# A change to a kernel

A Trainium2 kernel in raw Bass. Each change is traced through the code before it is run; then its result is given, and at the end why.

## The inputs

The reference program's inputs, by name, type and shape:

~~~text
x: float32 [2, 32, 512]
ctx_4096: float32 [2, 512, 512]
mask_1x1xSxS2_ff0: float32 [1, 1, 32, 512]
L0_xattn_x1_scale: float32 [1]
L0_xattn_x1_zp: float32 [1]
L0_xattn_x2_scale: float32 [1]
L0_xattn_x2_zp: float32 [1]
L0_attn_w_q: float32 [512, 512]
L0_attn_w_k: float32 [512, 512]
L0_attn_w_v: float32 [512, 512]
L0_attn_w_o: float32 [512, 512]
L0_ffn_router_w: float32 [512, 16]
L0_ffn_router_b: float32 [16]
L0_ffn_router_bias: float32 [16]
L0_ffn_ew1: float32 [16, 512, 128]
L0_ffn_eb1: float32 [16, 128]
L0_ffn_ew2: float32 [16, 512, 128]
L0_ffn_eb2: float32 [16, 128]
L0_ffn_ew3: float32 [16, 128, 512]
L0_ffn_eb3: float32 [16, 512]
L0_ffn_sw1: float32 [512, 256]
L0_ffn_sb1: float32 [256]
L0_ffn_sw2: float32 [512, 256]
L0_ffn_sb2: float32 [256]
L0_ffn_sw3: float32 [256, 512]
L0_ffn_sb3: float32 [512]
L1_xattn_Wq: float32 [4096, 512]
L1_xattn_Wk: float32 [1024, 512]
L1_xattn_Wv: float32 [1024, 512]
L1_xattn_Wo: float32 [512, 4096]
L1_xattn_q_norm_w: float32 [128]
L1_xattn_k_norm_w: float32 [128]
L1_attn_Wq: float32 [512, 512]
L1_attn_bq: float32 [512]
L1_attn_Wk: float32 [512, 512]
L1_attn_bk: float32 [512]
L1_attn_Wv: float32 [512, 512]
L1_attn_bv: float32 [512]
L1_attn_Wo: float32 [512, 512]
L1_attn_bo: float32 [512]
L1_ffn_W: float32 [512, 512]
L1_ffn_b: float32 [512]
L1_ffn_A: float32 [64, 512]
L1_ffn_B: float32 [512, 64]
L1_ffn_gate_w: float32 [4, 512]
L1_ffn_gate_b: float32 [4]
~~~

## The kernel

This version passes the check below. Parts that the changes do not touch are left out, as marked.

~~~python
from contextlib import ExitStack
import numpy as np
import concourse.bass as bass
from concourse import mybir
F32 = mybir.dt.float32
F32R = mybir.dt.float32r
BF16 = mybir.dt.bfloat16
ALU = mybir.AluOpType
ACT = mybir.ActivationFunctionType
AX_X = mybir.AxisListType.X
P = 128
B, S, D = 2, 32, 512
T = B * S
CTX = 512
KC = D // P
NH, DK = 32, 16
DV = DK + 1
HPC = P // DK
E, INTER, GROUPS = 16, 128, 4
H, KVH, HD = 32, 8, 128
GH = H // KVH
LN_EPS = 1e-5
BIG = 1e30
RANKS = (8, 16, 32, 64)
THRESH4 = 4 * float(np.float32(0.001))
MAGIC = 1.5 * 2.0 ** 23
QMID = 128.0
C_ID, C_HM, C_T16, C_T4 = 0, 128, 136, 392
C_QW, C_KW, C_RB, C_RBIAS, C_GB, C_Q = 408, 409, 410, 426, 442, 446
C_N = 450
FB_EB, FB_SB, FB_SB3, FB_N = 0, 2048, 2304, 2816
L_AG, L_BT, L_ROWS, L_QKB, L_N = 0, 272, 784, 2320, 2832
SLOT = 2048
SLOTS = 5
(I_WK, I_WQ, I_WV, I_WO, I_W1A, I_W2A, I_SH, I_W1B, I_W2B, I_W3, I_SW3, I_XQ, I_XO) = (
    0, 1, 2, 3, 4, 6, 8, 9, 11, 13, 17, 18, 26)
ITEMS = 34
FILL = [("start", 4), ("start2", 4), ("start3", 4), ("quant", 4), ("quant2", 8), ("mix", 8), ("ln1", 1), ("heads", 3), ("soft1", 6), ("pv1", 3),
        ("ln2", 9), ("ln2b", 1), ("route", 0), ("ffn1", 2), ("ffn2", 0), ("ffn3", 3), ("ffn4", 2), ("ln3", 5), ("ln3b", 1), ("q0", 5), ("rest", 51), ("last", 4)]
WARM = [("first", 14), ("norm4", 11), ("turn4", 3), ("soft2", 8), ("pv2", 1), ("lo", 3), ("move", 2), ("norm5", 11), ("turn5", 3), ("rank", 2)]
UNITS, TILES = 32, 8
KUNITS = 16
K_FIRST = TILES
FILL_TO = {}
_n = 0
for _name, _k in FILL:
    FILL_TO[_name] = (_n, _n + _k)
    _n += _k
assert _n == 4 * UNITS
SEMS = """
x_in cst_in fb_in rw_in ctx_in0 ctx_in1 raw_in0 raw_in1 raw_in2 raw_in3 raw_in4 raw_in5 raw_in6 raw_in7
raw_in8 raw_in9 raw_in10 raw_in11 raw_in12 raw_in13 raw_in14 mask_in
late_in l1w_in0 l1w_in1 l1w_in2 l1w_in3 l1w_in4 out_done
slot0 slot1 slot2 slot3 slot4 item_used high_done low_done
warm_ready dve_step const_ready scal_ready
var_ready rstd_ready xn_ready xnT_psum xT_ready
xq_ready xqT_psum xqT_ready ctx_aff q2_ready mix_done x_new
hk_ready hq_ready hkT_psum hqT_psum kbd_ready qT_sb vbd_zero vbd_ready s_done s_shift e_done pt_ready o_done ot_ready
router_done lg_ready re_done gate_ready gateT_psum gateT_ready
silu_in silu_done h_ready hT_psum hT_ready
qsq_done qms_ready rq_ready qn_ready qnT_psum qTx_ready
kv_unit_done kraw_ready kms_ready kms_eps rk_ready kn_ready kT_psum kT_ready v_ready
# ... lines 63 to 67 left out
def build(nc, x_d, cst_d, fb_d, rw_d, ctx_d, kv_d, items_d, mask_d, late_d, l1w_d, out_d):
    with ExitStack() as ctx:
        def sb(name, shape, dt=F32):
            return ctx.enter_context(nc.sbuf_tensor(name, shape, dt))
        s = {name: ctx.enter_context(nc.semaphore(name)) for name in SEMS}
        ring = sb("ring", [P, SLOTS, SLOT])
        with nc.sbuf_tensor("cts", [P, 2, B, SLOT], F32R) as cts, nc.sbuf_tensor("wsp", [P, 2, 2, SLOT], F32R) as wsp:
            pass
        lastw = sb("lastw", [P, 8, SLOT])
        kT = sb("kT", [P, KVH, B, CTX])
        V = sb("V", [P, 2, TILES, 512])
        r1 = sb("r1", [P, FB_N])
        r2 = sb("r2", [P, 3072])
        x = sb("x", [T, D])
        xn = sb("xn", [T, D])
        xT = sb("xT", [P, KC, T])
        cst = sb("cst", [P, C_N])
        ksq = sb("ksq", [P, 512])
        kn = sb("kn", [P, 3, 512])
        nmask = kn[:, 2, :]
        sc = sb("sc", [P, 260])
        ps = ctx.enter_context(nc.psum_tensor("ps", [P, 8, 512], F32))
        ctxn = V[:, 1]
        q2 = ring[:, SLOTS - 1, :].bitcast(BF16).rearrange("p (g n) -> p g n", n=512)
# ... lines 92 to 98 left out
        PIECES = [(("c", 0), 0, 512)] + [(("w", 0), 512 * kc, 512) for kc in range(KC)]
# ... lines 100 to 102 left out
        ACT_SPLIT_AFTER = {2: (8, 9, 10, 11), 4: (12,), 13: (13,), 18: (14,)}
        DVE_SPLIT_AFTER = {6: (12,), 13: (13,), 18: (14,)}
        l1w = [lastw[:, i, :].rearrange("p (k n) -> p k n", k=KC) for i in range(5)]
        otx = lastw[:, 5, :].rearrange("p (h t) -> p h t", t=T)
        late = lastw[:, 6:8, :].rearrange("p a n -> p (a n)")[:, 0:L_N]
# ... lines 108 to 133 left out
        lp, at = r2[:, 2048:2560], r2[:, 2560:3072]
        of = lastw[:, 5, 0:256].rearrange("p (i t) -> p i t", i=4)
        xm, xmT = lastw[0:T, 5, 256:320], lastw[0:T, 5, 320:384]
        SBANKS = (6, 0, 1)
        QPARTS = [(n, 8 * j, 8 * j + 8) for j, n in enumerate((3, 4, 5, 6))]
        KPARTS = [(7, 0, 8), (0, 8, 16), (1, 16, 24), (2, 24, 28), (3, 28, 32)]
        ident = cst[:, C_ID:C_ID + P]
        hmask = cst[:, C_HM:C_HM + HPC]
        st6, mv = sc[0:T, 0:6], sc[0:T, 6:8]
        ve, rstd = sc[0:T, 8:9], sc[0:T, 9:10]
        nhalf = sc[:, 10:14]
        r1s, r2s, off1, off2, sss, rsum, row = (sc[:, 14:15], sc[:, 15:16], sc[:, 16:17], sc[:, 17:18], sc[:, 18:19],
                                                sc[0:T, 19:20], sc[0:T, 20:21])
        rstd2 = sc[:, 9:10]
        nw = sc[:, 22:23]
        mx, sm, rc = sc[:, 24:40], sc[:, 40:56], sc[:, 56:72]
        kms = [sc[:, 80 + 4 * i:84 + 4 * i] for i in range(2)]
        rk = [sc[:, 88 + 4 * i:92 + 4 * i] for i in range(2)]
        lg, re, score, gate = sc[:, 96:112], sc[:, 112:128], sc[:, 128:144], sc[:, 144:160]
        gsel = sc[:, 160:168]
        gm, g4, pen4, rz = sc[:, 168:172], sc[:, 172:176], sc[:, 176:180], sc[:, 180:184]
        ms = sc[:, 184:200]
        pmx, psm, prc = sc[:, 200:216], sc[:, 216:232], sc[:, 232:248]
        ge, gsc = sc[0:T, 248:252], sc[0:T, 252:256]
        rw_t = sb("rw_t", [P, 64])
        pairs = r2[:, 0:256].rearrange("p (i j) -> p i j", j=16)
        pairs2 = r2[:, 256:512].rearrange("p (i j) -> p i j", j=16)
        def bank(n):
            return ps[:, n, :]
        def halves(n, lo=0, w=256):
            return [ps[T * h:T * h + T, n, lo:lo + w] for h in range(2)]
        def slot(i):
            return ring[:, i % SLOTS, :]
        def key_of(u):
            return u - K_FIRST if 0 <= u - K_FIRST < KUNITS else None
        def value_of(u):
            return None if key_of(u) is not None else u if u < K_FIRST else u - KUNITS
        def turned(n):
            return key_of(n // 4 - 3) if n % 4 == 1 else None
        def ended(n0, n1):
            return [u for u in range(UNITS) if n0 <= 4 * u + 3 < n1]
        def kms_q(m):
            return sc[:, 112 + 4 * m:116 + 4 * m]
        def copy_qk(copy, eng, first):
            for dst, parts, psum, ready in ((qd, QPARTS, "qd_psum", "qd_ready"), (kd, KPARTS, "kd_psum", "kd_ready")):
                for j in range(first, len(parts), 2):
                    n, h0, h1 = parts[j]
                    eng.wait_ge(s[psum], j + 1)
                    copy(dst[:, :, h0:h1], ps[0:DK, n, 0:T * (h1 - h0)].rearrange("p (n t) -> p t n", t=T))\
                        .then_inc(s[ready], 1)
        def wait_low(eng, i):
            eng.wait_ge(s["low_done"], i + 1)
        block = ctx.enter_context(nc.Block())
        @block.sync
        def _(sp):
            def load_item(i):
                if i >= SLOTS:
                    sp.wait_ge(s["item_used"], i - SLOTS + 1)
                if i == SLOTS - 1:
                    sp.wait_ge(s["mix_done"], 1)
                sp.dma_start(slot(i), items_d[i]).then_inc(s[f"slot{i % SLOTS}"], 16)
            def load_raw(i):
                key, lo, n = PIECES[i]
                if key == ("w", 2):
                    wait_low(sp, 11)
                if key == ("w", 3):
                    sp.wait_ge(s["q2_ready"], B)
                sp.dma_start(raw[key][:, lo:lo + n], kv_d[key[1] + 2 * (key[0] == "w")][:, lo:lo + n])\
                  .then_inc(s[f"raw_in{i}"], 16)
            for i in range(8):
                load_raw(i)
            sp.dma_start(x[:, :], x_d).then_inc(s["x_in"], 16)
            sp.dma_start(cst[:, :], cst_d).then_inc(s["cst_in"], 16)
            for b in range(B):
                sp.dma_start(ctxn[:, 4 * b:4 * b + 4, :], ctx_d[:, 4 * b:4 * b + 4, :]).then_inc(s[f"ctx_in{b}"], 16)
                if b == 0:
                    for i in range(8, 12):
                        load_raw(i)
            load_raw(12)
            load_item(0)
            for i in range(1, 4):
                load_item(i)
            sp.dma_start(rw_t[:, :], rw_d).then_inc(s["rw_in"], 16)
            for i in range(4, 9):
                load_item(i)
                if i == 6:
                    load_raw(13)
                if i == 7:
                    sp.wait_ge(s["item_used"], I_WO + 1)
                    sp.dma_start(fb[:, :], fb_d).then_inc(s["fb_in"], 16)
            load_raw(14)
            for i in range(9, ITEMS - 8 + SLOTS):
                load_item(i)
            sp.wait_ge(s["kT_psum"], KUNITS)
            for g in range(4):
                sp.dma_start(nmask[S * g:S * g + S, :], mask_d).then_inc(s["mask_in"], 16)
            sp.wait_ge(s["kv_unit_done"], UNITS)
            for i in range(5):
                sp.dma_start(lastw[:, i, :], l1w_d[i]).then_inc(s[f"l1w_in{i}"], 16)
            sp.dma_start(late, late_d).then_inc(s["late_in"], 16)
            for i in range(ITEMS - 8 + SLOTS, ITEMS):
                load_item(i)
            for h in range(2):
                sp.wait_ge(s["fin_ready"], h + 1)
                sp.dma_start(out_d[:, 256 * h:256 * h + 256], x[:, 256 * h:256 * h + 256]).then_inc(s["out_done"], 16)
            sp.wait_ge(s["out_done"], 32)
        @block.tensor
        def _(pe):
            def fill(name):
                n0, n1 = FILL_TO[name]
                for n in range(n0, n1):
                    u, kc = n // 4, n % 4
                    part, tile = u // TILES, u % TILES
                    b, c = tile // 4, tile % 4
# ... lines 248 to 265 left out
                    if ki is not None:
# ... lines 267 to 271 left out
                        mm.then_inc(s["kT_psum"], 1)
            def warm(name, n, src=None):
                src = cst[:, 0:256].bitcast(BF16) if src is None else src
                for _ in range(dict(WARM)[name]):
                    pe.matmul(bank(n), src[:, 0:P], src, start=True, stop=True)
            def item(i):
                pe.wait_ge(s[f"slot{i % SLOTS}"], 16 * (i // SLOTS + 1))
            def turn_xn(n):
                pe.wait_ge(s["xn_ready"], n)
                for kc in range(KC):
                    mm = pe.transpose(ps[:, 5, T * kc:T * kc + T], xn[:, P * kc:P * kc + P], ident[0:T, 0:T])
                mm.then_inc(s["xnT_psum"], 1)
            def project(n, lhs, w, start=True, stop=True):
                for kc in range(KC):
                    for h in range(2):
                        mm = pe.matmul(halves(n)[h], lhs[:, kc, :], w[:, kc, 256 * h:256 * h + 256],
                                       start=(start and kc == 0), stop=(stop and kc == KC - 1), skip_group_check=True)
                return mm
            pe.wait_ge(s["warm_ready"], 1)
            warm("first", 7, kn[:, 0, 0:256].bitcast(BF16))
            fill("start")
# ... lines 293 to 313 left out
            fill("ln1")
            pe.wait_ge(s["xT_ready"], 1)
            for i, n in ((I_WK, 7), (I_WQ, 3)):
                item(i)
                project(n, xT, slot(i).rearrange("p (k n) -> p k n", k=KC)).then_inc(s["item_used"], 1)
            def turn_heads(src, ready, n, done):
                pe.wait_ge(s[ready], 1)
                for j in range(2):
                    mm = pe.transpose(ps[:, n, P * j:P * j + P], src[:, P * j:P * j + P], ident)
                mm.then_inc(s[done], 1)
# ... lines 324 to 357 left out
            fill("ln2b")
            pe.wait_ge(s["xT_ready"], 2)
            pe.wait_ge(s["rw_in"], 16)
            for kc in range(KC):
# ... lines 362 to 366 left out
            def expert_in(i, n):
                for a in range(2):
                    item(i + a)
                    w = slot(i + a).rearrange("p (k h n) -> p k h n", k=2, h=2)
                    for k in range(2):
                        for h in range(2):
                            mm = pe.matmul(ps[T * h:T * h + T, n, :], xT[:, 2 * a + k, :], w[:, k, h, :],
                                           start=(a == 0 and k == 0), stop=(a == 1 and k == 1))
                    mm.then_inc(s["item_used"], 1)
# ... lines 376 to 390 left out
            def turn_h(src, n, w):
                pe.wait_ge(s["h_ready"], n)
                if n == 1:
                    pe.wait_ge(s["xT_ready"], 2)
                else:
                    pe.wait_ge(s["hT_ready"], n - 1)
                for j in range(w):
                    mm = pe.transpose(ps[:, 5, P * j:P * j + P], src[:, P * j:P * j + P], ident)
                mm.then_inc(s["hT_psum"], 1)
# ... lines 400 to 421 left out
            pe.wait_ge(s["gate_ready"], 1)
            pe.transpose(ps[0:E, 7, 256:256 + T], gate[0:T, :], ident[0:T, 0:T]).then_inc(s["gateT_psum"], 1)
            w3 = slot(I_SW3)
            for e in range(2):
# ... lines 426 to 435 left out
            fill("ln3b")
            pe.wait_ge(s["xT_ready"], 3)
            def turn_q(m):
                pe.wait_ge(s["qn_ready"], m + 1)
                if m >= 1:
                    pe.wait_ge(s["qTx_ready"], 2 * m)
                for j in range(4):
                    mm = pe.transpose(ps[:, 5, P * j:P * j + P], qn[m % 2][:, P * j:P * j + P], ident)
                mm.then_inc(s["qnT_psum"], 1)
# ... lines 445 to 459 left out
            NU = KVH * B
            pe.wait_ge(s["kT_ready"], KUNITS)
            pe.wait_ge(s["qTx_ready"], 8)
            def out_heads(g):
                i = I_XO + g
                item(i)
                pe.wait_ge(s["otx_ready"], 2 * g + 2)
                w = slot(i).rearrange("p (j n) -> p j n", j=GH)
                for j in range(GH):
                    for h in range(2):
                        mm = pe.matmul(halves(7)[h], otx[:, GH * g + j, :], w[:, j, 256 * h:256 * h + 256],
                                       start=(g == 0 and j == 0), stop=(g == KVH - 1 and j == GH - 1),
                                       skip_group_check=True)
                mm.then_inc(s["item_used"], 1)
# ... lines 474 to 497 left out
                        pe.wait_ge(s["otx_ready"], u - 1)
                    for j in range(4):
                        mm = pe.matmul(ps[:, 3 + u % 2, 0:P], V[:, g // 4, 4 * b + j, HD * (g % 4):HD * (g % 4) + HD],
                                       ptb[u % 2][:, P * j:P * j + P], start=(j == 0), stop=(j == 3))
                    mm.then_inc(s["ox_done"], 1)
                if u >= 3 and u % 2 == 1:
                    out_heads(u // 2 - 1)
            out_heads(KVH - 1)
            warm("norm4", 6)
            turn_xn(4)
            warm("turn4", 6)
            pe.wait_ge(s["xT_ready"], 4)
            for n, i, done in ((0, 0, "lq_done"), (2, 2, "lv_done"), (1, 1, "lk_done")):
                pe.wait_ge(s[f"l1w_in{i}"], 16)
                project(n, xT, l1w[i]).then_inc(s[done], 1)
            for w, (src, parts, done) in enumerate(((lq, QPARTS, "qd_psum"), (lk, KPARTS, "kd_psum"))):
                pe.wait_ge(s["lqk_sb"], w + 1)
                if w == 1:
                    pe.wait_ge(s["lv_sb"], 1)
# ... lines 517 to 545 left out
            for j in range(4):
                for c in range(4):
                    src = heads_out[S * c:S * c + S, :].rearrange("p (t i j) -> p j i t", i=4, j=4)[:, j]
                    dst = ps[S * j:S * j + S, c, 0:64].rearrange("p (i t) -> p i t", i=4)
                    mm = pe.matmul(dst, ident[S * c:S * c + S, S * c:S * c + S], src, start=True, stop=True)
            mm.then_inc(s["of_psum"], 1)
            pe.wait_ge(s["l1w_in3"], 16)
            warm("move", 5)
            pe.wait_ge(s["of_ready"], 1)
            project(4, of, l1w[3]).then_inc(s["ly_done"], 1)
            warm("norm5", 0)
            turn_xn(5)
            warm("turn5", 0)
            pe.wait_ge(s["xT_ready"], 5)
            for kc in range(KC):
                mm = pe.matmul(ps[0:T, 4, 0:68], xT[:, kc, :], late[:, L_AG + 68 * kc:L_AG + 68 * kc + 68],
                               start=(kc == 0), stop=(kc == KC - 1))
            mm.then_inc(s["xa_done"], 1)
            pe.wait_ge(s["l1w_in4"], 16)
            project(3, xT, l1w[4], stop=False)
            warm("rank", 0)
            pe.wait_ge(s["xm_ready"], 1)
            pe.transpose(ps[0:T, 2, 0:T], xm, ident[0:T, 0:T]).then_inc(s["xmT_psum"], 1)
            pe.wait_ge(s["xmT_ready"], 1)
            for h in range(2):
                pe.matmul(halves(3)[h], xmT, late[0:T, L_BT + 256 * h:L_BT + 256 * h + 256],
                          start=False, stop=True, skip_group_check=True).then_inc(s["f_done"], 1)
        @block.vector
        def _(dve):
            steps = [0]
            def link(ins):
                steps[0] += 1
                ins.then_inc(s["dve_step"], 1)
                dve.wait_ge(s["dve_step"], steps[0])
            def evac(name):
                for u in ended(*FILL_TO[name]):
                    v = key_of(u - 1)
                    if v is not None:
                        dve.wait_ge(s["rk_ready"], v + 1)
                        for g in range(4):
                            cols = kn[:, v % 3, HD * g:HD * g + HD]
                            ins = dve.tensor_scalar(cols, cols, rk[v % 2][:, g:g + 1], None, ALU.mult)
                        ins.then_inc(s["kn_ready"], 1)
                    for i in DVE_SPLIT_AFTER.get(u, ()):
                        split(i)
            def split(i):
                key, lo, n = PIECES[i]
                dve.wait_ge(s["high_done"], i + 1)
                hi, low = hi_lo[key]
                dve.tensor_tensor(low[:, lo:lo + n], raw[key][:, lo:lo + n], hi[:, lo:lo + n].bitcast(F32),
                                  ALU.subtract).then_inc(s["low_done"], 1)
            def normalise(n):
                link(dve.bn_stats(st6, x[:, :]))
                link(dve.bn_aggr(mv, st6))
                dve.tensor_scalar(ve, mv[:, 1:2], LN_EPS, None, ALU.add).then_inc(s["var_ready"], 1)
                dve.wait_ge(s["rstd_ready"], n + 1)
                ins = dve.tensor_scalar(xn[:, :], x[:, :], mv[:, 0:1], rstd, ALU.subtract, ALU.mult)
                if n:
                    ins.then_inc(s["xn_ready"], 1)
                else:
                    link(ins)
            def centre(n):
                link(dve.bn_stats(st6, x[:, :]))
                link(dve.bn_aggr(mv, st6))
                dve.tensor_scalar(ve, mv[:, 1:2], LN_EPS, None, ALU.add).then_inc(s["var_ready"], 1)
                dve.tensor_scalar(xn[:, :], x[:, :], mv[:, 0:1], None, ALU.subtract).then_inc(s["xn_ready"], 1)
                dve.wait_ge(s["rstd_ready"], n + 1)
                link(dve.tensor_copy(rstd2[T:P, :], rstd))
            def add_halves(n):
                a = dve.tensor_tensor(x[:, 0:256], halves(n)[0], x[:, 0:256], ALU.add)
                link(a)
                link(dve.tensor_tensor(x[:, 256:512], halves(n)[1], x[:, 256:512], ALU.add))
            dve.memset(kn[:, 0, 0:256], 1.0).then_inc(s["warm_ready"], 1)
            dve.memset(nhalf, -0.5).then_inc(s["const_ready"], 1)
            dve.memset(onesb, 1.0).then_inc(s["const_ready"], 1)
            for i in range(8):
                split(i)
            dve.wait_ge(s["cst_in"], 16)
            q = cst[:, C_Q:C_Q + 4]
            dve.tensor_copy(r1[0:T, 400:432].bitcast(BF16), ident[0:T, 0:T]).then_inc(s["const_ready"], 1)
            dve.reciprocal(r1s, q[:, 0:1])
            dve.reciprocal(r2s, q[:, 2:3]).then_inc(s["scal_ready"], 1)
# ... lines 628 to 635 left out
            link(dve.tensor_scalar(xn[:, :], xn[:, :], 0.0, 255.0, ALU.max, ALU.min))
            dve.tensor_scalar(xq, xn[:, :], MAGIC, MAGIC + QMID, ALU.add, ALU.subtract).then_inc(s["xq_ready"], 1)
            dve.wait_ge(s["xq_ready"], 1)
            link(dve.tensor_reduce(rsum, xq, AX_X, ALU.add))
            link(dve.scalar_tensor_tensor(row, off1[0:T, :], float(CTX), rsum, ALU.mult, ALU.add))
            link(dve.tensor_scalar(row, row, off2[0:T, :], None, ALU.mult))
            for b in range(B):
# ... lines 643 to 647 left out
                dve.tensor_scalar(q2[:, 4 * b:4 * b + 4, :], ctxn[:, 4 * b:4 * b + 4, :], MAGIC, MAGIC + QMID,
                                  ALU.add, ALU.subtract).then_inc(s["q2_ready"], 1)
            dve.wait_ge(s["mix_done"], 1)
            link(dve.tensor_scalar(mixt, ps[T:P, 4, :], off1[0:T, :], row, ALU.mult, ALU.add))
# ... lines 652 to 670 left out
            link(dve.tensor_reduce(mx, s3, AX_X, ALU.max))
            dve.tensor_tensor(s3, s3, mx.unsqueeze(2).to_broadcast(wide), ALU.subtract).then_inc(s["s_shift"], 1)
            dve.wait_ge(s["e_done"], 1)
            link(dve.tensor_reduce(sm, e3, AX_X, ALU.add))
# ... lines 675 to 693 left out
            def top2(vals, n, tri, keep):
                a, b2 = pairs[:, 0:n, 0:n], pairs2[:, 0:n, 0:n]
                other, own = vals.unsqueeze(1).to_broadcast([P, n, n]), vals.unsqueeze(2).to_broadcast([P, n, n])
                dve.tensor_tensor(a, other, own, ALU.is_gt)
                link(dve.tensor_tensor(b2, other, own, ALU.is_equal))
                link(dve.tensor_tensor(b2, b2, tri, ALU.mult))
                link(dve.tensor_tensor(a, a, b2, ALU.add))
                link(dve.tensor_reduce(keep, a, AX_X, ALU.add))
                link(dve.tensor_scalar(keep, keep, 1.5, None, ALU.is_lt))
# ... lines 703 to 715 left out
            def inner(r):
                eb = fb[:, 1024 * r:1024 * r + 1024]
                dve.wait_ge(s["item_used"], (I_W1A, I_W1B)[r] + 2)
                dve.tensor_tensor(fa, bank(3), eb[:, 0:512], ALU.add).then_inc(s["silu_in"], 1)
            def gated(r):
                eb = fb[:, 1024 * r:1024 * r + 1024]
                dve.wait_ge(s["item_used"], (I_W2A, I_W2B)[r] + 2)
                link(dve.tensor_tensor(bank(4), bank(4), eb[:, 512:1024], ALU.add))
                dve.wait_ge(s["silu_done"], (1, 3)[r])
                if r == 1:
                    dve.wait_ge(s["hT_psum"], 1)
                for j in range(4):
                    ins = dve.scalar_tensor_tensor(fh[:, P * j:P * j + P], fs[:, P * j:P * j + P],
                                                   gsel[:, 4 * r + j:4 * r + j + 1], bank(4)[:, P * j:P * j + P],
                                                   ALU.mult, ALU.mult)
                ins.then_inc(s["h_ready"], 1)
# ... lines 732 to 753 left out
            for m in range(4):
                dve.wait_ge(s["qsq_done"], m + 1)
                link(dve.tensor_reduce(kms_q(m), qsq.rearrange("p (g d) -> p g d", d=HD), AX_X, ALU.add))
                dve.tensor_scalar(kms_q(m), kms_q(m), 1.0 / HD, LN_EPS, ALU.mult, ALU.add).then_inc(s["qms_ready"], 1)
                dve.wait_ge(s["rq_ready"], m + 1)
                if m >= 2:
# ... lines 760 to 768 left out
            NU = KVH * B
            def out_copy(u):
                g, b = u // B, u % B
                dve.wait_ge(s["ox_done"], u + 1)
                dve.tensor_copy(otx[:, GH * g:GH * g + GH, S * b:S * b + S],
                                ps[:, 3 + u % 2, 0:P].rearrange("p (h t) -> p h t", h=GH)).then_inc(s["otx_ready"], 1)
            for u in range(NU + 2):
# ... lines 776 to 783 left out
                if u >= 1 and u <= NU:
                    v = u - 1
                    dve.wait_ge(s["pexp_done"], v + 1)
                    link(dve.reciprocal(prc[:, v:v + 1], psm[:, v:v + 1]))
                    dve.tensor_scalar(pb[v % 3], pb[v % 3], prc[:, v:v + 1], None, ALU.mult).then_inc(s["pn_ready"], 1)
                if u >= 4:
                    out_copy(u - 4)
            for u in range(NU - 2, NU):
                out_copy(u)
            dve.wait_ge(s["item_used"], ITEMS)
            add_halves(7)
            centre(4)
            dve.wait_ge(s["late_in"], 16)
            qkb = late[:, L_QKB:L_QKB + 512]
            rows = late[0:T, L_ROWS:L_ROWS + 1536]
            dve.wait_ge(s["lq_done"], 1)
            dve.scalar_tensor_tensor(lq, ps[:, 0, 0:256], rstd2, qkb[:, 0:256], ALU.mult, ALU.add)\
               .then_inc(s["lqk_sb"], 1)
            dve.wait_ge(s["lv_done"], 1)
            for h in range(2):
                ins = dve.scalar_tensor_tensor(lv[:, 256 * h:256 * h + 256], halves(2)[h], rstd2[T * h:T * h + T, :],
                                               rows[:, 256 * h:256 * h + 256], ALU.mult, ALU.add)
            ins.then_inc(s["lv_sb"], 1)
            dve.wait_ge(s["lv_sb"], 1)
            dve.transpose(kn[0:T, 1, :], lv).then_inc(s["vg_ready"], 1)
            dve.wait_ge(s["lk_done"], 1)
            dve.scalar_tensor_tensor(lk, ps[:, 1, 0:256], rstd2, qkb[:, 256:512], ALU.mult, ALU.add)\
               .then_inc(s["lqk_sb"], 1)
            copy_qk(dve.tensor_copy, dve, 1)
            half = [P, 8, S]
            for f in range(2):
# ... lines 815 to 819 left out
                link(dve.tensor_reduce(m, s3, AX_X, ALU.max))
                dve.tensor_tensor(lp3, s3, m.unsqueeze(2).to_broadcast(half), ALU.subtract).then_inc(s["ls_shift"], 1)
            for f in range(2):
                cols = slice(256 * f, 256 * f + 256)
                dve.wait_ge(s["le_done"], f + 1)
                link(dve.scalar_tensor_tensor(lp[:, cols], bank(4 + f)[:, 0:256], THRESH4, lp[:, cols],
                                              ALU.is_gt, ALU.mult))
                dve.transpose(at[:, cols], lp[:, cols]).then_inc(s["at_ready"], 1)
            for f in range(2):
                dve.wait_ge(s["lo_done"], f + 1)
                o3 = bank(6 + f)[:, 0:8 * DV].rearrange("p (t d) -> p t d", d=DV)
                link(dve.reciprocal(rc[:, 8 * f:8 * f + 8].unsqueeze(2), o3[:, :, DK:DV]))
                dve.tensor_tensor(heads_out[:, P * f:P * f + P].rearrange("p (t d) -> p t d", d=DK), o3[:, :, 0:DK],
                                  rc[:, 8 * f:8 * f + 8].unsqueeze(2).to_broadcast([P, 8, DK]), ALU.mult)\
                   .then_inc(s["lo_ready"], 1)
            link(dve.tensor_tensor(x[:, :], x[:, :], rows[:, 512:1024], ALU.add))
            dve.wait_ge(s["ly_done"], 1)
            add_halves(4)
            centre(5)
            before = sc[0:T, 72:80]
            dve.memset(before[:, 0:1], 0.0)
            link(dve.tensor_tensor(x[:, :], x[:, :], rows[:, 1024:1536], ALU.add))
            dve.wait_ge(s["xa_done"], 1)
            link(dve.scalar_tensor_tensor(gsc, ps[0:T, 4, 64:68], rstd, cst[0:T, C_GB:C_GB + 4], ALU.mult, ALU.add))
            dve.tensor_reduce(rz[0:T, 0:1], gsc, AX_X, ALU.max, negate=True).then_inc(s["ge_in"], 1)
            dve.wait_ge(s["ge_done"], 1)
            top, inv, f = rz[0:T, 1:2], rz[0:T, 2:3], lg[0:T, 0:8]
            dve.tensor_copy(before[:, 1:2], ge[:, 0:1])
            dve.tensor_tensor(before[:, 2:4], ge[:, 0:1].to_broadcast([T, 2]), ge[:, 1:2].to_broadcast([T, 2]), ALU.max)
            link(dve.tensor_reduce(top, ge, AX_X, ALU.max))
            dve.tensor_tensor(before[:, 4:8], before[:, 2:3].to_broadcast([T, 4]), ge[:, 2:3].to_broadcast([T, 4]), ALU.max)
            link(dve.reciprocal(inv, top))
            link(dve.scalar_tensor_tensor(f, before, top, top.to_broadcast([T, 8]), ALU.is_lt, ALU.mult))
            dve.scalar_tensor_tensor(xm.rearrange("p (i j) -> p i j", j=8),
                                     ps[0:T, 4, 0:64].rearrange("p (i j) -> p i j", j=8), inv,
                                     f.unsqueeze(2).to_broadcast([T, 8, 8]), ALU.mult, ALU.mult)\
               .then_inc(s["xm_ready"], 1)
            dve.wait_ge(s["xmT_psum"], 1)
            dve.tensor_copy(xmT, ps[0:T, 2, 0:T]).then_inc(s["xmT_ready"], 1)
            for h in range(2):
                dve.wait_ge(s["f_done"], 2)
                cols = x[:, 256 * h:256 * h + 256]
                dve.scalar_tensor_tensor(cols, halves(3)[h], rstd2[T * h:T * h + T, :], cols, ALU.mult, ALU.add)\
                   .then_inc(s["fin_ready"], 1)
        @block.scalar
        def _(act):
            def evac(name):
                n0, n1 = FILL_TO[name]
                for n in range(n0, n1):
                    u = n // 4
                    ki = turned(n)
                    if ki is not None:
                        act.wait_ge(s["kT_psum"], ki + 1)
                        g, b, c = 4 * (ki // TILES), ki % TILES // 4, ki % 4
                        act.activation(kT[:, g:g + 4, b, P * c:P * c + P],
                                       bank(2).rearrange("p (g n) -> p g n", g=4), ACT.Copy).then_inc(s["kT_ready"], 1)
                    if n % 4 != 3:
                        continue
                    act.wait_ge(s["kv_unit_done"], u + 1)
                    k = key_of(u)
                    if k is not None:
                        if k >= 3:
                            act.wait_ge(s["kT_psum"], k - 2)
                        act.activation(kn[:, k % 3, :], bank(u % 2), ACT.Copy).then_inc(s["kraw_ready"], 1)
                        act.wait_ge(s["kraw_ready"], k + 1)
                        if k >= 2:
                            act.wait_ge(s["rk_ready"], k - 1)
                        if k:
                            act.wait_ge(s["kms_ready"], k)
                        for g in range(4):
                            head = slice(HD * g, HD * g + HD)
                            ins = act.activation(ksq[:, head], kn[:, k % 3, head], ACT.Square,
                                                 scale=float(HD ** -0.5), accum_out=kms[k % 2][:, g:g + 1])
                        ins.then_inc(s["kms_ready"], 1)
                    else:
                        v = value_of(u)
                        act.activation(V[:, v // TILES, v % TILES, :], bank(u % 2), ACT.Copy)\
                           .then_inc(s["v_ready"], 1)
                    for i in ACT_SPLIT_AFTER.get(u, ()):
                        split(i)
            def split(i):
                key, lo, n = PIECES[i]
                act.wait_ge(s[f"raw_in{i}"], 16)
                if key[0] == "w" and key[1] >= 2:
                    act.wait_ge(s["kv_unit_done"], TILES * (key[1] - 1))
                act.activation(hi_lo[key][0][:, lo:lo + n], raw[key][:, lo:lo + n], ACT.Copy)\
                   .then_inc(s["high_done"], 1)
            def copy_xT(n):
                act.wait_ge(s["xnT_psum"], n)
                act.activation(xT[:, :, :], ps[:, 5, 0:256].rearrange("p (k t) -> p k t", k=KC), ACT.Copy)\
                   .then_inc(s["xT_ready"], 1)
            act.wait_ge(s["const_ready"], 1)
            act.activation(sc[:, 256:257], nhalf[:, 0:1], ACT.Copy)
            for i in range(8):
                split(i)
            def affine(b):
                act.wait_ge(s[f"ctx_in{b}"], 16)
                act.activation(ctxn[:, 4 * b:4 * b + 4, :], ctxn[:, 4 * b:4 * b + 4, :], ACT.Identity,
                               bias=cst[:, C_Q + 3:C_Q + 4], scale=r2s).then_inc(s["ctx_aff"], 1)
# ... lines 919 to 932 left out
            act.wait_ge(s["item_used"], I_WQ + 1)
            act.activation(hq, ps[:, 3, 0:256], ACT.Copy).then_inc(s["hq_ready"], 1)
            act.wait_ge(s["hqT_psum"], 1)
            act.activation(qTs.rearrange("p (h j) t -> p h j t", h=2),
                           ps[:, 5, 0:256].rearrange("p (j h t) -> p h j t", j=2, h=2), ACT.Copy).then_inc(s["qT_sb"], 1)
            act.wait_ge(s["item_used"], I_WV + 1)
            act.wait_ge(s["vbd_zero"], 1)
# ... lines 940 to 947 left out
            act.wait_ge(s["o_done"], 1)
            act.activation(ots, ps[:, 4, 0:256].rearrange("p (c t) -> p c t", c=KC), ACT.Copy).then_inc(s["ot_ready"], 1)
            evac("pv1")
            evac("ln2")
# ... lines 952 to 955 left out
            def copy_hT(n, dst, w):
                act.wait_ge(s["hT_psum"], n)
                act.activation(dst, ps[:, 5, 0:w], ACT.Copy).then_inc(s["hT_ready"], 1)
            evac("route")
            act.wait_ge(s["silu_in"], 1)
# ... lines 961 to 973 left out
            act.wait_ge(s["gateT_psum"], 1)
            act.activation(gateT, ps[0:E, 7, 256:256 + T], ACT.Copy).then_inc(s["gateT_ready"], 1)
            evac("ln3")
            copy_xT(3)
            evac("ln3b")
            def copy_qT(m):
                act.wait_ge(s["qnT_psum"], m + 1)
                for a in range(2):
                    act.activation(qTx[:, 4 * a + m].rearrange("p b (j t) -> p b j t", j=GH),
                                   bank(5).rearrange("p (j a b t) -> p a b j t", j=GH, a=2, b=B)[:, a], ACT.Copy,
                                   scale=nw).then_inc(s["qTx_ready"], 1)
            for m in range(4):
                act.wait_ge(s["item_used"], I_XQ + 2 * m + 2)
                if m:
                    act.wait_ge(s["qms_ready"], m)
                act.activation(qsq, bank((3, 4, 6, 7)[m]), ACT.Square).then_inc(s["qsq_done"], 1)
                if m:
                    copy_qT(m - 1)
            evac("q0")
            copy_qT(3)
            act.activation(sc[:, 257:258], nhalf[:, 0:1], ACT.Exp)
            evac("rest")
            NU = KVH * B
            for u in range(NU + 2):
                if u < NU:
                    act.wait_ge(s["pmax_ready"], u + 1)
                    act.activation(pb[u % 3], pb[u % 3], ACT.Exp, bias=pmx[:, u:u + 1], scale=-1.0,
                                   accum_out=psm[:, u:u + 1]).then_inc(s["pexp_done"], 1)
                if u == 0:
                    evac("last")
                if u >= 2:
                    v = u - 2
                    act.wait_ge(s["ptx_psum"], v + 1)
                    if v >= 2:
                        act.wait_ge(s["ox_done"], v - 1)
                    act.activation(ptb[v % 2], bank((2, 5)[v % 2]), ACT.Copy).then_inc(s["ptx_ready"], 1)
            copy_xT(4)
            copy_qk(lambda out, src: act.activation(out, src, ACT.Copy), act, 0)
            for f in range(2):
                act.wait_ge(s["ls_shift"], f + 1)
                act.activation(lp[:, 256 * f:256 * f + 256], lp[:, 256 * f:256 * f + 256], ACT.Exp, scale=0.25)\
                   .then_inc(s["le_done"], 1)
            act.wait_ge(s["of_psum"], 1)
            act.activation(of.rearrange("p i (c t) -> p i c t", c=4),
                           ps[:, 0:4, 0:64].rearrange("p c (i t) -> p i c t", i=4), ACT.Copy)\
               .then_inc(s["of_ready"], 1)
            copy_xT(5)
            act.wait_ge(s["ge_in"], 1)
            act.activation(ge, gsc, ACT.Exp, bias=rz[0:T, 0:1]).then_inc(s["ge_done"], 1)
        @block.gpsimd
        def _(pool):
            def evac(name):
                for u in ended(*FILL_TO[name]):
                    k = key_of(u)
                    if k is not None:
                        pool.wait_ge(s["kms_ready"], k + 1)
                        pool.tensor_scalar(kms[k % 2], kms[k % 2], LN_EPS, None, ALU.add).then_inc(s["kms_eps"], 1)
                        pool.wait_ge(s["kms_eps"], k + 1)
                        if k >= 2:
                            pool.wait_ge(s["kn_ready"], k - 1)
                        pool.tensor_tensor(rk[k % 2], kms[k % 2], nhalf, ALU.pow).then_inc(s["rk_ready"], 1)
            def rsqrt_var(n):
                pool.wait_ge(s["var_ready"], n + 1)
                pool.tensor_tensor(rstd, ve, nhalf[0:T, 0:1], ALU.pow).then_inc(s["rstd_ready"], 1)
            pool.memset(vbd, 0.0).then_inc(s["vbd_zero"], 1)
            pool.wait_ge(s["const_ready"], 1)
            rsqrt_var(0)
            rsqrt_var(1)
            for name in ("mix", "ln1", "heads", "soft1", "pv1"):
                evac(name)
            rsqrt_var(2)
            for name in ("ln2", "ln2b", "route", "ffn1", "ffn2", "ffn3", "ffn4"):
                evac(name)
            rsqrt_var(3)
            evac("ln3")
            evac("ln3b")
            for m in range(4):
                pool.wait_ge(s["qms_ready"], m + 1)
                pool.tensor_tensor(kms_q(m), kms_q(m), nhalf, ALU.pow).then_inc(s["rq_ready"], 1)
            evac("q0")
            evac("rest")
            evac("last")
            rsqrt_var(4)
            pool.memset(vg2[:, DK, :], 1.0).then_inc(s["vg2_ones"], 1)
            pool.wait_ge(s["vg2_ones"], 1)
            pool.wait_ge(s["vg_ready"], 1)
            for c in range(4):
                tb, th = c // 2, c % 2
                pool.tensor_copy(vg2[S * c:S * c + S, 0:DK, :], vg[S * tb:S * tb + S, :, 16 * th:16 * th + 16])\
                    .then_inc(s["vg2_ready"], 1)
            rsqrt_var(5)
def kernel(**inputs):
    import concourse.bacc as _bacc
    from concourse.bass_utils import run_bass_kernel_spmd as _run
    i = {k: np.asarray(v) for k, v in inputs.items()}
    f32 = np.float32
    def chunks(w, n=P):
        return w.reshape(-1, n, w.shape[1]).transpose(1, 0, 2)
    def rep(v, n=P):
        return np.broadcast_to(v.reshape(1, -1), (n, v.size))
    x_d = i["x"].reshape(T, D)
# ... lines 1075 to 1078 left out
        np.eye(P, dtype=f32), np.kron(np.eye(HPC, dtype=f32), np.ones((DK, 1), f32)), tri(16), tri(4),
# ... lines 1080 to 1082 left out
    ], axis=1)
# ... lines 1084 to 1107 left out
        np.repeat(eb.transpose(2, 1, 0, 3).reshape(2, 2048), T, axis=0),
        np.repeat(sbs.transpose(1, 0, 2).reshape(2, 256), T, axis=0), rep(i["L0_ffn_sb3"])], axis=1)
    rw_d = chunks(i["L0_ffn_router_w"]).reshape(P, 64)
    mask_d = i["mask_1x1xSxS2_ff0"].reshape(S, CTX)
    by_d = lambda w: w.reshape(2, 16, DK, -1).transpose(2, 1, 0, 3).reshape(D, -1)
    lwo = i["L1_attn_Wo"].T.reshape(2, 16, 4, 4, D).transpose(3, 1, 0, 2, 4).reshape(P, SLOT)
    l1w_d = np.stack([chunks(i["L1_attn_Wq"].T).reshape(P, SLOT), chunks(i["L1_attn_Wk"].T).reshape(P, SLOT),
                      chunks(by_d(i["L1_attn_Wv"]).T).reshape(P, SLOT), lwo, chunks(i["L1_ffn_W"].T).reshape(P, SLOT)])
    ag = chunks(np.concatenate([i["L1_ffn_A"].T, i["L1_ffn_gate_w"].T], axis=1)).reshape(P, 272)
    bt = np.concatenate([i["L1_ffn_B"].T, np.zeros((P - 64, D), f32)])
    qkb = np.concatenate([np.repeat(i[f"L1_attn_b{n}"].reshape(2, 256), T, axis=0) for n in "qk"], axis=1)
    late_d = np.concatenate([ag, bt, rep(by_d(i["L1_attn_bv"])), rep(i["L1_attn_bo"]), rep(i["L1_ffn_b"]), qkb], axis=1)
    nc = _bacc.Bacc("TRN2", target_bir_lowering=False, num_devices=1)
    arrays, args = {}, []
    for name, a in (("x", x_d), ("cst", cst_d), ("fb", fb_d), ("rw", rw_d), ("ctx", ctx_d), ("kv", kv_d),
                    ("items", items_d), ("mask", mask_d), ("late", late_d), ("l1w", l1w_d)):
        a = np.ascontiguousarray(a)
        arrays[f"in_{name}"] = a
        args.append(nc.dram_tensor(f"in_{name}", a.shape, mybir.dt.from_np(a.dtype), kind="ExternalInput").ap())
    out = nc.dram_tensor("out_latents", (T, D), F32, kind="ExternalOutput").ap()
    build(nc, *args, out)
# ... lines 1129 to 1131 left out
~~~

## The check

Each version is built for the chip and then run in the instruction-level simulator with its race detector on. The run must end, and the outputs must be finite and agree with the reference within bounds. A version can fail by a data race, a semaphore race, a deadlock, NaN or inf, wrong values, a read of memory that it has not written, or a refusal by the build. The simulator fills memory that was never written with NaN and refuses most reads of bytes that still belong to an earlier tile. The race detector takes semaphore waits and drains, with what follows from them, as order. Queue order serves between TensorE's matmuls and transposes, except in the row-tile case below; on another engine it does not order a compute instruction's write after an earlier compute instruction's read, whatever the distance. It also counts as data races, when nothing orders them, two engines on one PSUM bank and 32-partition quadrant, reads included; two matmuls from different row tiles of one tiling mode into one bank and quadrant; and two Pool instructions in which different Q7 cores both read or both write the same 16 partitions, the cores being counted from each operand's start partition. A wait on an engine's compute instruction covers its earlier compute instructions. Most reads of SBUF or PSUM bytes last written under another tensor's name are refused, padding included.

## Change 1, to the kernel above

~~~diff
--- before.py
+++ after.py
@@ -29,7 +29,7 @@
 C_QW, C_KW, C_RB, C_RBIAS, C_GB, C_Q = 408, 409, 410, 426, 442, 446
 C_N = 450
 FB_EB, FB_SB, FB_SB3, FB_N = 0, 2048, 2304, 2816
-L_AG, L_BT, L_ROWS, L_QKB, L_N = 0, 272, 784, 2320, 2832
+L_AG, L_BT, L_ROWS, L_QKB, L_N = 0, 272, 784, 1808, 2320
 SLOT = 2048
 SLOTS = 5
 (I_WK, I_WQ, I_WV, I_WO, I_W1A, I_W2A, I_SH, I_W1B, I_W2B, I_W3, I_SW3, I_XQ, I_XO) = (
@@ -50,7 +50,7 @@
 SEMS = """
 x_in cst_in fb_in rw_in ctx_in0 ctx_in1 raw_in0 raw_in1 raw_in2 raw_in3 raw_in4 raw_in5 raw_in6 raw_in7
 raw_in8 raw_in9 raw_in10 raw_in11 raw_in12 raw_in13 raw_in14 mask_in
-late_in l1w_in0 l1w_in1 l1w_in2 l1w_in3 l1w_in4 out_done
+x_up late_in l1w_in0 l1w_in1 l1w_in2 l1w_in3 l1w_in4 out_done
 slot0 slot1 slot2 slot3 slot4 item_used high_done low_done
 warm_ready dve_step const_ready scal_ready
 var_ready rstd_ready xn_ready xnT_psum xT_ready
@@ -78,8 +78,10 @@
         V = sb("V", [P, 2, TILES, 512])
         r1 = sb("r1", [P, FB_N])
         r2 = sb("r2", [P, 3072])
-        x = sb("x", [T, D])
-        xn = sb("xn", [T, D])
+        xw = sb("xw", [P, D])
+        xnw = sb("xnw", [P, D])
+        x, x2 = xw[0:T, :], xw[:, 0:256]
+        xn, xn2 = xnw[0:T, :], xnw[:, 0:256]
         xT = sb("xT", [P, KC, T])
         cst = sb("cst", [P, C_N])
         ksq = sb("ksq", [P, 512])
@@ -145,6 +147,7 @@
         r1s, r2s, off1, off2, sss, rsum, row = (sc[:, 14:15], sc[:, 15:16], sc[:, 16:17], sc[:, 17:18], sc[:, 18:19],
                                                 sc[0:T, 19:20], sc[0:T, 20:21])
         rstd2 = sc[:, 9:10]
+        st12, st_own, st_other, mv2, ve2 = sc[:, 112:124], sc[:, 112:118], sc[:, 118:124], sc[:, 124:126], sc[:, 8:9]
         nw = sc[:, 22:23]
         mx, sm, rc = sc[:, 24:40], sc[:, 40:56], sc[:, 56:72]
         kms = [sc[:, 80 + 4 * i:84 + 4 * i] for i in range(2)]
@@ -233,9 +236,8 @@
             sp.dma_start(late, late_d).then_inc(s["late_in"], 16)
             for i in range(ITEMS - 8 + SLOTS, ITEMS):
                 load_item(i)
-            for h in range(2):
-                sp.wait_ge(s["fin_ready"], h + 1)
-                sp.dma_start(out_d[:, 256 * h:256 * h + 256], x[:, 256 * h:256 * h + 256]).then_inc(s["out_done"], 16)
+            sp.wait_ge(s["fin_ready"], 1)
+            sp.dma_start(out_d[:, 0:256], xw[0:T, 0:256]).then_inc(s["out_done"], 16)
             sp.wait_ge(s["out_done"], 32)
         @block.tensor
         def _(pe):
@@ -280,6 +282,11 @@
                 pe.wait_ge(s["xn_ready"], n)
                 for kc in range(KC):
                     mm = pe.transpose(ps[:, 5, T * kc:T * kc + T], xn[:, P * kc:P * kc + P], ident[0:T, 0:T])
+                mm.then_inc(s["xnT_psum"], 1)
+            def turn_x2(n):
+                pe.wait_ge(s["xn_ready"], n)
+                for j in range(2):
+                    mm = pe.transpose(ps[:, 5, P * j:P * j + P], xn2[:, P * j:P * j + P], ident)
                 mm.then_inc(s["xnT_psum"], 1)
             def project(n, lhs, w, start=True, stop=True):
                 for kc in range(KC):
@@ -504,7 +511,7 @@
                     out_heads(u // 2 - 1)
             out_heads(KVH - 1)
             warm("norm4", 6)
-            turn_xn(4)
+            turn_x2(4)
             warm("turn4", 6)
             pe.wait_ge(s["xT_ready"], 4)
             for n, i, done in ((0, 0, "lq_done"), (2, 2, "lv_done"), (1, 1, "lk_done")):
@@ -554,7 +561,7 @@
             pe.wait_ge(s["of_ready"], 1)
             project(4, of, l1w[3]).then_inc(s["ly_done"], 1)
             warm("norm5", 0)
-            turn_xn(5)
+            turn_x2(5)
             warm("turn5", 0)
             pe.wait_ge(s["xT_ready"], 5)
             for kc in range(KC):
@@ -605,12 +612,15 @@
                 else:
                     link(ins)
             def centre(n):
-                link(dve.bn_stats(st6, x[:, :]))
-                link(dve.bn_aggr(mv, st6))
-                dve.tensor_scalar(ve, mv[:, 1:2], LN_EPS, None, ALU.add).then_inc(s["var_ready"], 1)
-                dve.tensor_scalar(xn[:, :], x[:, :], mv[:, 0:1], None, ALU.subtract).then_inc(s["xn_ready"], 1)
+                link(dve.bn_stats(st_own, x2))
+                dve.tensor_copy(st_other[0:T, :], st_own[T:P, :])
+                link(dve.tensor_copy(st_other[T:P, :], st_own[0:T, :]))
+                link(dve.bn_aggr(mv2, st12))
+                dve.tensor_scalar(ve2, mv2[:, 1:2], LN_EPS, None, ALU.add).then_inc(s["var_ready"], 1)
+                dve.tensor_scalar(xn2, x2, mv2[:, 0:1], None, ALU.subtract).then_inc(s["xn_ready"], 1)
                 dve.wait_ge(s["rstd_ready"], n + 1)
-                link(dve.tensor_copy(rstd2[T:P, :], rstd))
+            def add_both(n):
+                link(dve.tensor_tensor(x2, ps[:, n, 0:256], x2, ALU.add))
             def add_halves(n):
                 a = dve.tensor_tensor(x[:, 0:256], halves(n)[0], x[:, 0:256], ALU.add)
                 link(a)
@@ -790,19 +800,20 @@
                     out_copy(u - 4)
             for u in range(NU - 2, NU):
                 out_copy(u)
+            dve.wait_ge(s["x_up"], 1)
             dve.wait_ge(s["item_used"], ITEMS)
-            add_halves(7)
+            add_both(7)
             centre(4)
             dve.wait_ge(s["late_in"], 16)
             qkb = late[:, L_QKB:L_QKB + 512]
-            rows = late[0:T, L_ROWS:L_ROWS + 1536]
+            rows = late[:, L_ROWS:L_ROWS + 1024]
             dve.wait_ge(s["lq_done"], 1)
             dve.scalar_tensor_tensor(lq, ps[:, 0, 0:256], rstd2, qkb[:, 0:256], ALU.mult, ALU.add)\
                .then_inc(s["lqk_sb"], 1)
             dve.wait_ge(s["lv_done"], 1)
             for h in range(2):
                 ins = dve.scalar_tensor_tensor(lv[:, 256 * h:256 * h + 256], halves(2)[h], rstd2[T * h:T * h + T, :],
-                                               rows[:, 256 * h:256 * h + 256], ALU.mult, ALU.add)
+                                               rows[0:T, 256 * h:256 * h + 256], ALU.mult, ALU.add)
             ins.then_inc(s["lv_sb"], 1)
             dve.wait_ge(s["lv_sb"], 1)
             dve.transpose(kn[0:T, 1, :], lv).then_inc(s["vg_ready"], 1)
@@ -832,13 +843,13 @@
                 dve.tensor_tensor(heads_out[:, P * f:P * f + P].rearrange("p (t d) -> p t d", d=DK), o3[:, :, 0:DK],
                                   rc[:, 8 * f:8 * f + 8].unsqueeze(2).to_broadcast([P, 8, DK]), ALU.mult)\
                    .then_inc(s["lo_ready"], 1)
-            link(dve.tensor_tensor(x[:, :], x[:, :], rows[:, 512:1024], ALU.add))
+            link(dve.tensor_tensor(x2, x2, rows[:, 512:768], ALU.add))
             dve.wait_ge(s["ly_done"], 1)
-            add_halves(4)
+            add_both(4)
             centre(5)
             before = sc[0:T, 72:80]
             dve.memset(before[:, 0:1], 0.0)
-            link(dve.tensor_tensor(x[:, :], x[:, :], rows[:, 1024:1536], ALU.add))
+            link(dve.tensor_tensor(x2, x2, rows[:, 768:1024], ALU.add))
             dve.wait_ge(s["xa_done"], 1)
             link(dve.scalar_tensor_tensor(gsc, ps[0:T, 4, 64:68], rstd, cst[0:T, C_GB:C_GB + 4], ALU.mult, ALU.add))
             dve.tensor_reduce(rz[0:T, 0:1], gsc, AX_X, ALU.max, negate=True).then_inc(s["ge_in"], 1)
@@ -856,11 +867,8 @@
                .then_inc(s["xm_ready"], 1)
             dve.wait_ge(s["xmT_psum"], 1)
             dve.tensor_copy(xmT, ps[0:T, 2, 0:T]).then_inc(s["xmT_ready"], 1)
-            for h in range(2):
-                dve.wait_ge(s["f_done"], 2)
-                cols = x[:, 256 * h:256 * h + 256]
-                dve.scalar_tensor_tensor(cols, halves(3)[h], rstd2[T * h:T * h + T, :], cols, ALU.mult, ALU.add)\
-                   .then_inc(s["fin_ready"], 1)
+            dve.wait_ge(s["f_done"], 2)
+            dve.scalar_tensor_tensor(x2, ps[:, 3, 0:256], rstd2, x2, ALU.mult, ALU.add).then_inc(s["fin_ready"], 1)
         @block.scalar
         def _(act):
             def evac(name):
@@ -989,6 +997,7 @@
                 act.activation(qsq, bank((3, 4, 6, 7)[m]), ACT.Square).then_inc(s["qsq_done"], 1)
                 if m:
                     copy_qT(m - 1)
+            act.activation(xw[T:P, 0:256], x[:, 256:512], ACT.Copy).then_inc(s["x_up"], 1)
             evac("q0")
             copy_qT(3)
             act.activation(sc[:, 257:258], nhalf[:, 0:1], ACT.Exp)
@@ -1007,7 +1016,12 @@
                     if v >= 2:
                         act.wait_ge(s["ox_done"], v - 1)
                     act.activation(ptb[v % 2], bank((2, 5)[v % 2]), ACT.Copy).then_inc(s["ptx_ready"], 1)
-            copy_xT(4)
+            def copy_xT2(n):
+                act.wait_ge(s["xnT_psum"], n)
+                act.activation(xT[:, :, :].rearrange("p (h j) t -> p j h t", h=2),
+                               ps[:, 5, 0:256].rearrange("p (j h t) -> p j h t", j=2, h=2), ACT.Copy)\
+                   .then_inc(s["xT_ready"], 1)
+            copy_xT2(4)
             copy_qk(lambda out, src: act.activation(out, src, ACT.Copy), act, 0)
             for f in range(2):
                 act.wait_ge(s["ls_shift"], f + 1)
@@ -1017,9 +1031,11 @@
             act.activation(of.rearrange("p i (c t) -> p i c t", c=4),
                            ps[:, 0:4, 0:64].rearrange("p c (i t) -> p i c t", i=4), ACT.Copy)\
                .then_inc(s["of_ready"], 1)
-            copy_xT(5)
+            copy_xT2(5)
             act.wait_ge(s["ge_in"], 1)
             act.activation(ge, gsc, ACT.Exp, bias=rz[0:T, 0:1]).then_inc(s["ge_done"], 1)
+            act.wait_ge(s["fin_ready"], 1)
+            act.dma_start(out_d[:, 256:512], xw[T:P, 0:256]).then_inc(s["out_done"], 16)
         @block.gpsimd
         def _(pool):
             def evac(name):
@@ -1053,7 +1069,10 @@
             evac("q0")
             evac("rest")
             evac("last")
-            rsqrt_var(4)
+            def rsqrt_both(n):
+                pool.wait_ge(s["var_ready"], n + 1)
+                pool.tensor_tensor(rstd2, ve2, nhalf[:, 0:1], ALU.pow).then_inc(s["rstd_ready"], 1)
+            rsqrt_both(4)
             pool.memset(vg2[:, DK, :], 1.0).then_inc(s["vg2_ones"], 1)
             pool.wait_ge(s["vg2_ones"], 1)
             pool.wait_ge(s["vg_ready"], 1)
@@ -1061,7 +1080,7 @@
                 tb, th = c // 2, c % 2
                 pool.tensor_copy(vg2[S * c:S * c + S, 0:DK, :], vg[S * tb:S * tb + S, :, 16 * th:16 * th + 16])\
                     .then_inc(s["vg2_ready"], 1)
-            rsqrt_var(5)
+            rsqrt_both(5)
 def kernel(**inputs):
     import concourse.bacc as _bacc
     from concourse.bass_utils import run_bass_kernel_spmd as _run
@@ -1116,7 +1135,8 @@
     ag = chunks(np.concatenate([i["L1_ffn_A"].T, i["L1_ffn_gate_w"].T], axis=1)).reshape(P, 272)
     bt = np.concatenate([i["L1_ffn_B"].T, np.zeros((P - 64, D), f32)])
     qkb = np.concatenate([np.repeat(i[f"L1_attn_b{n}"].reshape(2, 256), T, axis=0) for n in "qk"], axis=1)
-    late_d = np.concatenate([ag, bt, rep(by_d(i["L1_attn_bv"])), rep(i["L1_attn_bo"]), rep(i["L1_ffn_b"]), qkb], axis=1)
+    two = lambda v: np.repeat(v.reshape(2, 256), T, axis=0)
+    late_d = np.concatenate([ag, bt, rep(by_d(i["L1_attn_bv"])), two(i["L1_attn_bo"]), two(i["L1_ffn_b"]), qkb], axis=1)
     nc = _bacc.Bacc("TRN2", target_bir_lowering=False, num_devices=1)
     arrays, args = {}, []
     for name, a in (("x", x_d), ("cst", cst_d), ("fb", fb_d), ("rw", rw_d), ("ctx", ctx_d), ("kv", kv_d),
~~~

### Trace

Step 1. Hunks in order.
- `L_QKB, L_N` become 1808 and 2320.
- Semaphore `x_up` is added.
- `x`, `xn` become views of `xw`, `xnw` [128,512]; `x2`, `xn2` are [128,256].
- `st12`, `st_own`, `st_other`, `mv2` take sc 112:126; `ve2` takes sc 8:9.
- sync stores only columns 0:256.
- `turn_x2` replaces `turn_xn` for n = 4, 5 (bank 5).
- `centre` is rewritten and loses its final linked copy; `add_both` is added.
- DVE waits `x_up`; `add_both(7)`, `add_both(4)`; `rows` is 1024 wide on 128 partitions; bias adds go to `x2`.
- The final update is one instruction.
- ACT gets the copy to `xw[T:P, 0:256]`, `copy_xT2`, and a store at the end.
- Pool gets `rsqrt_both(4)` and `rsqrt_both(5)`.
- `late_d` is built with `two`.

Step 2. Layout of `late`. The widths are ag 272, bt 512, bv 512, bo 256, b 256, qkb 512, a total of 2320. bv starts at 784, so `rows[:, 512:768]` is bo, `rows[:, 768:1024]` is b, and qkb is at 784+1024 = 1808. `two(v)` puts v[0:256] on partitions 0-63 and v[256:512] on 64-127, which is the `x2` layout. The DMA fills all 128 partitions. These counts agree.

Step 3. Space. `xw` and `xnw` keep 2048 bytes per partition each, and a tensor of 64 partitions reserves the same bytes on all 128. There is no growth.

Step 4. Who fills `xw[T:P, 0:256]` before `add_both(7)`? ACT does, with `act.activation(xw[T:P, 0:256], x[:, 256:512], ACT.Copy)`, after the m loop. At m = 3 ACT has waited `item_used` >= I_XQ+8 = 25, so PE has projected from the third xT. That came from `xn_ready` 3, hence after DVE's writes of x for ln3. DVE then waits `x_up` >= 1 before writing `x2`. Lines 732-753 are left out, so a later write of x there cannot be judged. Rows 0:64, columns 256:512 are no longer written by the printed lines. Partitions move 0 to 64, both quadrant starts. Ordered as far as the print shows.

Step 5. Transposes. `turn_x2` at j writes ps[p, 128j + 64h + t] = x[t, 256h + 128j + p], which is chunk kc = 2h + j. `copy_xT2` reads "p (j h t)" as p j h t and writes xT viewed "p (h j) t" as p j h t. Chunk 2h + j receives the right block. The source is [128,128] with the full `ident`, and all 128 rows of `xn2` were written by `centre`. Values hold.

Step 6. Statistics. `bn_stats(st_own, x2)` covers 256 columns on each partition and is linked. The two copies exchange halves into disjoint rows of `st_other`; the link on the second covers the first, since a wait on an engine's compute instruction covers its earlier compute instructions. `bn_aggr(mv2, st12)` joins both halves and is linked. Are sc 112:126 busy? `kms_q(m)` takes 112:128 in the q phase. Its readers precede the normalised q's that PE needs, and DVE waits `item_used` ITEMS afterwards. `lg[0:T, 0:8]` is 96:104 and `gsc` is 252:256, so neither overlaps.

Step 7. Pool: `rsqrt_both(4)` waits `var_ready` 5, reads `ve2` and `nhalf[:, 0:1]`, and writes `rstd2`. All operands are in SBUF and start at partition 0, so each Q7 core serves its own partitions. DVE waits `rstd_ready` 5 before reading `rstd2`. For n = 5, DVE's earlier reads of `rstd2` (lq, lv, lk) come before the `var_ready` 6 increment, so Pool's overwrite follows them. `rstd` is rows 0:64 of the same column, still valid for `gsc`. Nothing is open here.

Step 8. What went with the removed `link(dve.tensor_copy(rstd2[T:P, :], rstd))`? Its wait on `dve_step` also covered the preceding `tensor_scalar(xn[:, :], x[:, :], ...)`. Now `centre` ends at `dve.wait_ge(s["rstd_ready"], n + 1)`. Pool's increment depends on `var_ready`, which is raised by `dve.tensor_scalar(ve2, ...)`, the instruction before the `xn2` one. So that wait orders `ve2` and earlier, but says nothing of `dve.tensor_scalar(xn2, x2, mv2[:, 0:1], ...)`, which signals only `xn_ready`.

Step 9. Does that matter after `centre(4)`? The next write of `x2` is `x2, x2, rows[:, 512:768]`, after `lq_done` and more. PE raised `lq_done` after `xT_ready` 4, which follows `xnT_psum` and `xn_ready` 4. The read of `x2` is complete there. This one closes.

Step 10. After `centre(5)`? DVE runs:
`dve.memset(before[:, 0:1], 0.0)`
`link(dve.tensor_tensor(x2, x2, rows[:, 768:1024], ALU.add))`
and only afterwards `dve.wait_ge(s["xa_done"], 1)`. The `memset` carries no semaphore. The link's wait comes after the write it belongs to. From the issue of the `xn2` instruction to the issue of the `x2` write the only wait is `rstd_ready` >= 6, which per step 8 does not reach the `xn2` instruction. The write covers all of `x2`, [128,256], exactly the bytes being read.

Step 11. Could queue order or the DVE pipeline close it? The check states that on an engine other than TensorE queue order does not order a write after an earlier read, at any distance. The Trainium skill's VectorE page describes DRAIN as a start-to-start gap and not a visibility fence, so it supplies no semaphore order either. No explicit drain is printed. The write-after-read pair stays unordered on every schedule.

Step 12. Remaining places. `add_both(4)` waits `ly_done`, and the bo addition before it is linked. The final `scalar_tensor_tensor` waits `f_done` 2, and its earlier write of `x2` was linked. Sync and ACT each wait `fin_ready` 1 and add 16 to `out_done`; the only wait is 32, the full total, so no partial count is consumed. Both stores read disjoint partitions. ps[:, 3, 0:256] equals both `halves(3)`. No cycle appears: ACT's `x_up` copy depends only on earlier steps.

Step 13. Weighing. Layout, values, transposes and the other waits hold. The fault met first is in `centre(5)`: the linked copy whose wait also covered the read of x is gone, so the in-place bias add to `x2` follows the `xn2` read with no order. A data race report is forecast, independent of timing.

Verdict before the run: it fails with a data race (chance of passing: 5 in 100).

### Result

The version passed the check. It also gave the right result on a Trainium2 chip.

## Why change 1 passed

A near version failed with a data race:

~~~text
RaceCondition: Serialization hazard (Pool instruction with Q7 core 4 writing SBUF partitions 64-79 then Pool instruction with Q7 core 0 writing SBUF partitions 64-79): the earlier instruction is Pool instruction #23 and engine Pool is only synchronized with Pool instructions through #22 when the current instruction issues; two Q7 cores both reading, or both writing, the same 16 SBUF partitions at the same time can corrupt data and hang the Pool engine (seen on trn2 hardware). Make the Pool engine wait for the earlier instruction's completion before it issues the current one.
Earlier instruction:
[cut]
~~~

From that version to this one:

~~~diff
--- before.py
+++ after.py
@@ -998,4 +998,5 @@
                 if m:
                     copy_qT(m - 1)
+            act.activation(xw[T:P, 0:256], x[:, 256:512], ACT.Copy).then_inc(s["x_up"], 1)
             evac("q0")
             copy_qT(3)
@@ -1061,5 +1062,4 @@
                 evac(name)
             rsqrt_var(3)
-            pool.tensor_copy(xw[T:P, 0:256], x[:, 256:512]).then_inc(s["x_up"], 1)
             evac("ln3")
             evac("ln3b")
~~~

The riskiest new access is the move of x's right half to partitions 64-127: `act.activation(xw[T:P, 0:256], x[:, 256:512], ACT.Copy).then_inc(s["x_up"], 1)`. On ACT it has no Q7 cores, and `dve.wait_ge(s["x_up"], 1)` orders it before `add_both(7)`.

The near version did the copy on Pool, with a destination starting at partition 64, so core 0 writes 64-79. The message reports core 4 writing those partitions in Pool instruction #23, with Pool synchronised only through #22. Likely #23 is a preceding full-height operation such as `pool.tensor_tensor(rk[k % 2], ...)`; the cut message does not name it. The rule comes from the message and the check: two cores writing the same 16 partitions need a completion wait.

The remaining Pool copies into `vg2` at starts 32, 64 and 96 meet full-height neighbours too. `pool.wait_ge(s["vg2_ones"], 1)` protects them in front. Behind them, `rsqrt_both(5)` waits `var_ready` 6, reached only after the attention output, whose matmuls' wait on `vg2_ready` is likely but not printed.

For the `xn2` read followed by the `x2` write, no printed semaphore gives order; the pass shows only that the checker did not report it.

The trace in hindsight. Steps 10, 11 and 13 failed. Step 10 quotes `link(dve.tensor_tensor(x2, x2, rows[:, 768:1024], ALU.add))`, and step 13 makes its write after the `xn2` read a certain report. Under the check's wording the reading is defensible, and steps 8 and 10 list the waits correctly; the run refutes the certainty, and what accepts the pair is not shown. Both accesses use the same `x2` pattern, with `memset` between, so element by element the write plausibly trails the read; step 11 never weighed this. Whether that is why the checker accepts it is not established.

Step 7 closed Pool with "each Q7 core serves its own partitions", from start 0 alone. It did not compare with the copies to `vg2[S * c:S * c + S, ...]`, where at c = 2 core 0 writes 64-79 and `rsqrt_both(5)` has core 4 there. The `var_ready` wait is what matters. Step 4 checked the producer's order but not why its engine matters. It also miscounted: I_XQ is 18, so I_XQ+8 is 26, not 25; the order it draws from that wait still holds.

To carry over. When a copy shifts partitions beside full-height Pool work, count the Q7 cores from each operand's start and look for a completion wait between Pool instructions, or see that the copy is on another engine with its own semaphore.
